# A change to a kernel

A Trainium2 kernel in Tile for eight cores. Each change is traced through the code before it is run; then its result is given, and at the end why.

## The inputs

From the reference program:

~~~python
kernel_name = 'mk_adaln_d1_jaxref_r8_e1b811'
~~~

The reference program's inputs, by name, type and shape, before any split over the cores:

~~~text
L0_attn_embeddings: bfloat16 [16, 256, 128]
L0_attn_guidance_trajectories: bfloat16 [64, 128]
L0_ffn_wqkv: bfloat16 [2, 128, 1536]
L0_ffn_q_scale: bfloat16 [2, 64]
L0_ffn_k_scale: bfloat16 [2, 64]
L0_ffn_wo: bfloat16 [2, 512, 128]
L0_ffn_ln_g: bfloat16 [2, 128]
L0_ffn_ln_b: bfloat16 [2, 128]
L0_ffn_w1: bfloat16 [2, 128, 682]
L0_ffn_b1: bfloat16 [2, 682]
L0_ffn_w2: bfloat16 [2, 341, 128]
L0_ffn_b2: bfloat16 [2, 128]
L0_c: bfloat16 [16, 128]
L0_wmod: bfloat16 [128, 768]
~~~

## The kernel

This version passes the check below. Parts that the changes do not touch are left out, as marked.

~~~python
import numpy as np
import ml_dtypes
import concourse.bass as bass
import concourse.tile as tile
from concourse import mybir
FP = mybir.dt.float32
BF = mybir.dt.bfloat16
HF = mybir.dt.float16
ACT = mybir.ActivationFunctionType
ALU = mybir.AluOpType
AX = mybir.AxisListType
B = 2
S = 256
D = 128
H = 8
HID = 341
CH = [(0, 114), (114, 114), (228, 113)]
# ... lines 18 to 24 left out
def _consts():
    cols = {}
    parts = []
    off = 0
    def add(name, a):
# ... lines 30 to 33 left out
        cols[name] = (off, a.shape[1])
# ... lines 35 to 53 left out
    e0 = off
# ... lines 55 to 77 left out
    sc = base[:, None] ** ((t[None, :] - 128) / 32.0)
    c, s_ = np.cos(fr), np.sin(fr)
    for nm, f in (("tq", np.sqrt(8.0) * sc), ("tk", np.sqrt(8.0) / sc)):
        add(nm, np.tile(np.concatenate([-s_ * f, c * f, s_ * f], 1), (4, 1)))
    add("cen", np.eye(128) - 1.0 / 128)
    add("avg", np.full((128, 128), 1.0 / 128))
    return np.concatenate(parts, 1).astype(np.float16), masks, cols, early, e0
class PB:
    def __init__(self, name, dt=FP):
        self.name, self.dt, self.t, self.left = name, dt, None, 0
# ... lines 88 to 93 stand in the diff
    def __init__(self):
        self.ops = []
        self.need = []
        self.aset = []
        self.cont = []
        self.tag = []
        self.cur = None
        self.avail = {}
# ... lines 102 to 107 stand in the diff
        self.aset.append(aset)
        self.cont.append(cont)
        self.tag.append(self.cur)
    def prepare(self):
        ops = self.ops
        n = len(ops)
        self.preds = preds = [set() for _ in range(n)]
# ... lines 115 to 119 left out
        for i, (eng, cost, fn, r, w) in enumerate(ops):
# ... lines 121 to 125 left out
            for k in w:
# ... lines 127 to 130 left out
                rd = readers.pop(k, [])
# ... lines 132 to 143 left out
    def solve(self, nbank=8, bias=None, choice=None, gamma=0.0, margin=0.0, hold=0.01):
# ... lines 145 to 147 left out
        ops, succ, banks, need, aset = self.ops, self.succ, self.banks, self.need, self.aset
# ... lines 149 to 176 left out
        while len(out) < n:
# ... lines 178 to 181 left out
            for e, lst in ready.items():
                ef = efree[e]
                bs, bi, cands = 1e9, -1, []
# ... lines 185 to 220 left out
            eng = engs[i]
# ... lines 222 to 245 left out
def P_(cols):
    return cols / 1200.0
def V_(cols, rate=1.04, ptr=0):
    return 0.065 + cols * rate / 1000.0 + 0.06 * ptr
def A_(cols, psum=True, ptr=0):
    return (0.05 if psum else 0.093) + cols * 0.000833 + 0.093 * ptr
def kernel(tc: tile.TileContext, ins: dict, outs: list) -> None:
    nc = tc.nc
    pe, dve, act, pool = nc.tensor, nc.vector, nc.scalar, nc.gpsimd
    blob, masks, cols, early, e0 = _consts()
    table = nc.inline_tensor(blob, name="const_blob")
# ... lines 257 to 263 left out
    ):
        def SB(name, shape, dt):
            return wp.tile(list(shape), dt, name=name)
        x = SB("x", [128, 2, 2, D], BF)
        cst = SB("cst", [128, ncol], HF)
        cT = SB("cT", [128, 2], BF)
        wmod = SB("wmod", [128, 6, D], BF)
        G = SB("G", [64, D], BF)
        identb = SB("identb", [128, 128], BF)
# ... lines 273 to 287 stand in the diff
            for hh in range(4):
# ... lines 289 to 294 stand in the diff
            nc.sync.dma_start(
                out=a[:], in_=ins["L0_ffn_wqkv"][l, :, :].rearrange("k (a h r e) -> k a h r e", a=3, h=H, r=2)
            )
            wqkv.append(a)
            if l == 0:
                nc.sync.dma_start(out=cst[:, early:], in_=table[:, early:])
                nc.sync.dma_start(out=identb[:], in_=idb[:, :])
                nc.sync.dma_start(out=msk[:], in_=mtable[:, :])
            wqk.append(SB("wqk%d" % l, [128, 2, 2, 2, 4, 32], BF))
            a = SB("wo%d" % l, [128, 4, D], BF)
            nc.sync.dma_start(out=a[:], in_=ins["L0_ffn_wo"][l, :, :].rearrange("(c p) d -> p c d", p=128))
            wo.append(a)
            a = SB("w1%d" % l, [128, 2 * HID], BF)
# ... lines 308 to 313 stand in the diff
            nc.sync.dma_start(out=a[:113, 2, :], in_=ins["L0_ffn_w2"][l, 228:341, :])
            w2.append(a)
            if l == 0:
                b1v = ins["L0_ffn_b1"][:, :].rearrange("l (h f) -> f (l h)", h=2)
                for c, (c0, cn) in enumerate(CH):
                    nc.sync.dma_start(out=b1b[:cn, :, :, c].rearrange("p l h -> p (l h)"), in_=b1v[c0 : c0 + cn, :])
        ident = C("ident")
        def const(name, v, dt=FP, shape=(128, 1)):
            t = SB(name, shape, dt)
            dve.memset(t[:], v)
            return t
        onescol = const("onescol", 1.0, BF)
        ones = const("ones", 1.0, HF, (128, 128))
        eps = const("eps", 1e-5)
# ... lines 328 to 337 stand in the diff
            for i in range(3):
                dve.memset(vaug[b][i][:, :, 64:65], 1.0)
        G4 = SB("G4", [64, D + 1], HF)
        pool.memset(G4[:, D : D + 1], 0.0)
        O = Plan()
        O.avail = {
            "x": 2.4, "c": 2.8, "wmod": 4.0, "cst0": 4.3, "G": 4.5, "cst1": 4.8, "cols": 8.5, "b1": 16.0, "wqkv0": 6.0, "cst2": 8.2,
            "identb": 8.4, "msk": 8.9, "wo0": 9.6, "w10": 10.0, "w20": 10.6, "wqkv1": 12.0, "wo1": 12.5, "w11": 13.0, "w21": 13.5,
        }
        cpool = [0]
        def T(nm, shape=(128, 2), dt=FP):
            cpool[0] += 1
            return SB("%s_%d" % (nm, cpool[0]), shape, dt)
        def cp(eng, out, in_):
            if eng == "ACT":
                act.copy(out, in_)
            elif eng == "DVE":
                dve.tensor_copy(out, in_)
            else:
                pool.tensor_copy(out, in_)
        def scale(eng, out, in_, s_):
            if eng == "ACT":
                act.mul(out, in_, s_)
            else:
                (dve if eng == "DVE" else pool).tensor_scalar(out, in_, s_, None, ALU.mult)
        def AD(cols):
            return {"ACT": A_(cols), "DVE": V_(cols)}
        def mm(out, l_, r_, start=True, stop=True, **kw):
            pe.matmul(out, l_, r_, start=start, stop=stop, **kw)
        O.cur = "m"
        th, den, om = T("th"), T("den"), T("om")
        scs = [T("sc", dt=BF) for _ in range(3)]
        O("ACT", A_(2, False), lambda: act.activation(th[:], cT[:], ACT.Exp, scale=-1.0), ["c"], ["th"])
# ... lines 371 to 394 stand in the diff
        O("DVE", V_(2), lambda: dve.tensor_scalar(ca06[:], mod1[:, 1, :], 0.6, None, ALU.mult), ["mod1"], ["ca06"])
        cg = T("cg", (128, 2, 2, D), HF)
        dgb = T("dgb", (128, 2, D), HF)
        for b in range(2):
            p_m = PB("p_m")
            for i in range(2):
                dg = T("dg", (128, 128), HF)
                src = ca06[:, b : b + 1] if i == 0 else cgT[:, 0, b : b + 1]
                O(
                    "DVE", V_(128, 0.26, 1), lambda dg=dg, src=src: dve.tensor_scalar(dg[:], ident, src, None, ALU.mult),
# ... lines 405 to 415 left out
        O.cur = "g"
# ... lines 417 to 419 left out
        O("DVE", V_(1), lambda: dve.tensor_scalar(gss[:], gss[:], 1e-16, None, ALU.max), ["gss"], ["gss2"])
        O("ACT", A_(1, False), lambda: act.activation(gl[:], gss[:], ACT.Ln), ["gss2"], ["gl"])
        O("ACT", A_(1, False), lambda: act.activation(grs[:], gl[:], ACT.Exp, scale=-0.5), ["gl"], ["grs"])
        O("DVE", V_(128, 0.26, 1), lambda: dve.tensor_scalar(gn[:], G[:], grs[:], None, ALU.mult), ["grs"], ["gn"])
# ... lines 424 to 426 left out
        O("POOL", 0.5, lambda: pool.tensor_scalar(G4[:, :D], G[:], 0.4, None, ALU.mult), ["G"], ["G4"])
# ... lines 428 to 432 left out
                        "POOL", 0.34, lambda l=l, j=j, g=g: pool.tensor_copy(
                            wqk[l][:, j, g, :, :, :], wqkv[l][:, j, 4 * g : 4 * g + 4, :, :].rearrange("k h r e -> k r h e")
                        ), ["wqkv%d" % l], [("wqk", l, j)],
                    )
        O.cur = "w"
        colT = T("colT", (128, 14))
        O("DVE", {"DVE": V_(14), "ACT": A_(14, False), "POOL": 0.12}, lambda g_: cp(g_, colT[:], colb[:]), ["cols"], ["colT"])
        b1c = T("b1c", (114, 2, 2, 3))
        for l in range(2):
            p_v = PB("p_v")
            def f(l=l, p_v=p_v):
                for hf in range(2):
                    for c, (c0, cn) in enumerate(CH):
                        c1 = hf * HID + c0
                        mm(
                            p_v.t[:cn, hf * 3 + c : hf * 3 + c + 1], w1[l][:, c1 : c1 + cn], colb[:, 10 + l : 11 + l],
                            True, True, skip_group_check=True,
                        )
            O("PE", 0.6, f, ["cols", "w1%d" % l], [p_v])
            def f(l=l, p_v=p_v):
                pb = p_v.t[:, 0:6].rearrange("p (h c) -> p h c", h=2)
# ... lines 454 to 459 stand in the diff
                "POOL", 1.9, lambda l=l: pool.tensor_scalar(w1s[l][:], w1[l][:], colT[:, 8 + l : 9 + l], None, ALU.mult),
                ["colT", "w1%d" % l], ["w1s%d" % l],
            )
        tabs = [T("tab", (128, 2, 2, 512), HF) for l in range(2)]
        for l in range(2):
            for j, nm in ((1, "tk"), (0, "tq")):
                for hf in range(2):
                    src = C(nm)[:, 256:768] if hf == 0 else C(nm)[:, 0:512]
                    O(
                        "DVE", {"DVE": V_(512, 0.26, 1), "ACT": A_(512, False, 1), "POOL": 1.53},
                        lambda g_, l=l, j=j, hf=hf, src=src: scale(
# ... lines 471 to 488 left out
                    "DVE", bcols, lambda i=i: dve.tensor_scalar(
                        dst[:, b, i, :], src[:, b, i, :], mv[:, i, 0:1], rs[:, i : i + 1], ALU.subtract, ALU.mult
                    ), [(tg, "rs", b), (tg, "mv", b)], [(tg, "n", b, i)],
                )
        def front(b):
# ... lines 494 to 497 left out
            def f():
                for i in range(2):
                    mm(p_d.t[:, :256], xn[:, b, i, :], d[i], i == 0, i == 1)
# ... lines 501 to 504 left out
            O("DVE", V_(256, 1.04, 1), lambda: dve.tensor_scalar(difT[:], p_d.t[:, :256], m1, None, ALU.mult), [p_d, "mod1"], [("difT", b)])
            def f():
                for t in range(2):
                    ts = slice(t * 128, t * 128 + 128)
                    mm(p_dm.t[:, 128 + t : 129 + t], sqd[:, ts], onescol[:])
            O("PE", 0.06, f, [("sqd", b)], [p_dm])
            def f():
                for t in range(2):
                    ts = slice(t * 128, t * 128 + 128)
                    mm(p_dm.t[:, t * 64 : t * 64 + 64], difT[:, ts], gnT[:])
            O("PE", 0.11, f, [("difT", b), "gnT"], [p_dm])
            def f():
                for t in range(2):
                    for i in range(2):
                        mm(p_t.t[:, t * 128 : t * 128 + 128], d[i][:, t * 128 : t * 128 + 128], xn[:, b, i, :], i == 0, i == 1)
# ... lines 520 to 523 left out
            K = lambda *n: [(k, b) for k in n]
            O("DVE", V_(2), lambda: dve.tensor_scalar(msafe[:], mag2(), 1e-18, None, ALU.max), [p_dm], K("msafe"))
            O("DVE", V_(2), lambda: dve.tensor_scalar(val[:], mag2(), 1e-12, None, ALU.is_gt), [p_dm], K("val"))
# ... lines 527 to 531 left out
                "DVE", V_(128), lambda: dve.tensor_reduce(
                    dm[:], p_dm.t[:, :128].rearrange("p (k g) -> p k g", k=2), AX.X, ALU.max, negate=True
                ), [p_dm], K("dm"),
            )
            O("DVE", V_(2), lambda: dve.scalar_tensor_tensor(inv2[:], inv[:], 2.0, val[:], ALU.mult, ALU.mult), K("inv", "val"), K("inv2"))
            O("DVE", V_(2), lambda: dve.tensor_mul(nb[:], dm[:], inv2[:]), K("dm", "inv2"), K("nb"))
            for t in range(2):
                O(
                    "ACT", 0.385, lambda t=t: act.activation(
                        e[:, b, t, :], p_dm.t[:, t * 64 : t * 64 + 64], ACT.Exp, bias=nb[:, t : t + 1],
                        scale=inv2[:, t : t + 1], accum_out=esum[:, t : t + 1],
                    ), [p_dm] + K("nb", "inv2"), K("e"),
                )
            O("DVE", V_(2), lambda: dve.tensor_scalar(t1[:], ex[:], 1.0, None, ALU.add), K("ex"), K("t1"))
            O("DVE", V_(16), lambda: dve.reciprocal(t1[:], t1[:]), K("t1"), K("t2"))
            O("DVE", V_(2), lambda: dve.tensor_scalar(mw[:], t1[:], 2.0, -1.0, ALU.mult, ALU.add), K("t2"), K("mw"))
            O("DVE", V_(2), lambda: dve.scalar_tensor_tensor(alpha[:], mw[:], 0.5, inv2[:], ALU.mult, ALU.mult), K("mw", "inv2"), K("alpha"))
            O("POOL", 0.12, lambda: pool.tensor_copy(z[:, b, :, D : D + 1], mw[:, :, None]), K("mw"), K("z"))
            for t in range(2):
                O(
                    "DVE", V_(128, 1.04, 1), lambda t=t: dve.scalar_tensor_tensor(
                        z[:, b, t, :D], p_t.t[:, t * 128 : t * 128 + 128], alpha[:, t : t + 1], cg[:, b, 0, :], ALU.mult, ALU.mult
                    ), [p_t] + K("alpha", "cg"), K("z"),
# ... lines 555 to 558 left out
                    "DVE", 0.2, lambda t=t: dve.tensor_scalar(
                        eb[:, b, t, :], e[:, b, t, :], esum[:, t : t + 1], mw[:, t : t + 1], ALU.mult, ALU.mult
                    ), K("es", "mw"), K("eb"),
                )
            p_u, p_o = PB("p_u"), PB("p_o")
            w = [C("wp0"), C("wp1")]
            def f():
                for i in range(2):
                    mm(p_u.t[:64, 0:256], eb[:, b, i, :], w[i], i == 0, i == 1)
# ... lines 568 to 571 left out
            def f():
                for t in range(2):
                    for i in range(2):
                        mm(pv_()[:, t, :], w[i][:, t * 128 : t * 128 + 128], z[:, b, i, :], t == 0 and i == 0, False, skip_group_check=True)
            O("PE", P_(516), f, K("z") + ["cst1"], [p_o], need=2)
            def f():
                for t in range(2):
                    mm(pv_()[:, t, :], U[:, t * 128 : t * 128 + 128], G4[:], False, True, skip_group_check=True)
            O("PE", P_(258), f, K("U") + ["G4"], [p_o])
            ws, tr = T("ws"), T("tr", (128, 2, D))
            O("DVE", V_(2), lambda: dve.tensor_scalar(ws[:], pv_()[:, :, D], 1e-8, None, ALU.max), [p_o], K("ws"))
            O("DVE", V_(16), lambda: dve.reciprocal(ws[:], ws[:]), K("ws"), K("ws2"))
            for t in range(2):
                O(
                    "DVE", V_(128, 1.04, 1), lambda t=t: dve.scalar_tensor_tensor(
                        tr[:, t, :], pv_()[:, t, :D], ws[:, t : t + 1], cg[:, b, 1, :], ALU.mult, ALU.mult
                    ), [p_o] + K("ws2", "cg"), [("tr", b, t)],
                )
                O("DVE", V_(128), lambda t=t: dve.tensor_add(x1[:, b, t, :], tr[:, t, :], x[:, b, t, :]), [("tr", b, t)], [("x1", b, t)])
            layernorm(x1, hn, b, "y", lambda i: [("x1", b, i)], 0.28)
# ... lines 592 to 602 stand in the diff
                pp_ = ph(slice(64, 128))
                act.activation(
# ... lines 605 to 621 stand in the diff
        X_ = [[T("X", (128, 2, 512), HF) for j in range(2)] for b in range(2)]
        mAB = [[[T("mAB", (128, 2, 2, 256), HF) for h in range(2)] for j in range(2)] for b in range(2)]
        P__ = [T("P", (128, 4, 512), HF) for b in range(2)]
# ... lines 625 to 638 stand in the diff
                sq, lss, rb, X = sq_[b][j], lss_[b][j], rb_[b][j], X_[b][j]
                px = [PB("p_qk") for _ in range(2)]
                for hf in range(2):
                    def f(hf=hf, j=j, px=px):
                        for g in range(2):
                            mm(px[hf].t[:, g * 256 : g * 256 + 256], wqk[l][:, j, g, hf, :, :], xs)
                    O("PE", P_(512), f, [xk, ("wqk", l, j)], [px[hf]], need=3 - hf, cont=hf == 1)
                    O("ACT", A_(512), lambda hf=hf, sq=sq, px=px: act.activation(sq[:, hf, :], px[hf].t[:], ACT.Square), [px[hf]], [("sq", b, j, hf)])
                p_r = PB("p_r")
# ... lines 648 to 660 left out
                for hf in range(2):
                    O(
                        "DVE", V_(512), lambda hf=hf, X=X, rb=rb, px=px: dve.scalar_tensor_tensor(
                            X[:, hf, :], rb[:], 1e12, px[hf].t[:], ALU.min, ALU.mult
                        ), [px[hf], ("rb", b, j)], [("X", b, j, hf)],
                    )
                    def f(g_, hf=hf, X=X, j=j):
                        xin = X[:, hf, :].rearrange("p (g t) -> p g t", g=2)
                        tb = tabs[l][:, j, hf, :].rearrange("p (r t) -> p r t", r=2)
                        (dve if g_ == "DVE" else pool).tensor_tensor(
# ... lines 671 to 692 stand in the diff
                for ab in range(2):
                    for par in range(2):
                        for hh in range(4):
                            hs = slice(32 * hh, 32 * hh + 32)
                            if par == 0:
                                rhs = mr[hs, ab, None, :, :].broadcast_to([32, 2, 2, 128])
                            else:
                                rhs = mr[hs, ab, 1, None, :].broadcast_to([32, 4, 128])
                            mm(
                                pss[hh].t[64 * par : 64 * par + 64, :], idr[hs, ab, :], rhs, ab == 0, False,
# ... lines 703 to 721 stand in the diff
                        mt_in[b][:, 32 * hh : 32 * hh + 4], pss[hh].t.rearrange("p (k n) -> p k n", k=4), AX.X, ALU.max, negate=True
                    ), [pss[hh]], [("mt", b)],
                )
            p_mt = PB("p_mt", BF)
            O("PE", P_(128), lambda: pe.transpose(p_mt.t[:, :128], mt_in[b][:], identb[:]), [("mt", b), "identb"], [p_mt, ("pmt", b)], cont=True)
            O("DVE", V_(128, 0.52), lambda: dve.tensor_copy(mT[:], p_mt.t[:, :128]), [p_mt], [("mT", b)])
            O.cur = (b, l + 1, "st")
            pst = [PB("p_st%d" % hh) for hh in range(4)]
            def f():
                for ab in range(2):
                    for typ in (1, 0):
                        for hh in range(4):
                            hs = slice(32 * hh, 32 * hh + 32)
                            ov = pst[hh].t.rearrange("p (g w q) -> p g w q", g=2, w=4)
                            w0, nw = (1, 3) if typ else (0, 1)
                            mm(
                                ov[:, :, w0 : w0 + nw, :], mr[hs, ab, typ, :],
# ... lines 739 to 755 stand in the diff
                        for hh in range(4):
                            hs = slice(32 * hh, 32 * hh + 32)
                            mm(
                                pst[hh].t[:, g * 256 + p_ * 128 : g * 256 + p_ * 128 + 128],
                                C("selm%d" % (2 * g + p_))[hs, :], mT[hs, :],
                                False, True, tile_position=(32 * hh, 0), skip_group_check=True,
                            )
            O("PE", P_(512) + 0.11, f, [("mT", b)], pst)
            for hh in range(4):
# ... lines 765 to 767 left out
            for p_ in range(2):
                for g in range(2):
                    p_o = PB("p_o2")
                    def f(p_=p_, g=g, p_o=p_o):
                        for hh in range(4):
                            for par in range(2):
                                ki = 0 if p_ == 0 else 1 + par
                                q0 = g * 256 + 128 * p_ + 64 * par
                                mm(
                                    p_o.t[64 * par : 64 * par + 64, hh * 65 : hh * 65 + 65],
                                    P[:, hh, q0 : q0 + 64], vaug[b][ki][:, 4 * g + hh, :], tile_position=(0, 64 * par),
                                )
                    O("PE", 0.3, f, [("P", b)] + vk, [p_o])
# ... lines 781 to 791 stand in the diff
                for g in range(2):
                    def f(p_=p_, p_t=p_t, g=g):
                        for c in range(2 * g, 2 * g + 2):
                            pe.transpose(p_t.t[:, c * 128 : c * 128 + 128], on[:, p_, 2 * c : 2 * c + 2, :], ident)
                    O("PE", P_(256), f, [("on", b, p_, g)], [p_t])
                O(
                    "ACT", AD(512), lambda g_, p_=p_, p_t=p_t: cp(
                        g_, oT[:, :, 128 * p_ : 128 * p_ + 128], p_t.t[:, :512].rearrange("p (c t) -> p c t", c=4)
# ... lines 800 to 823 stand in the diff
            O("PE", P_(256), lambda: mm(p_c.t[:, :256], C("cen"), xs), [("xs", 2 * l + 1, b), "cst2"], [p_c], need=2)
            O("ACT", A_(256), lambda: act.activation(csq[:], p_c.t[:, :256], ACT.Square), [p_c], K("csq"))
            O("PE", P_(256), lambda: mm(p_var.t[:, :256], C("avg"), csq[:]), K("csq"), [p_var], cont=True)
            O("ACT", A_(256, True, 1), lambda: act.activation(lnv[:], p_var.t[:, :256], ACT.Ln, bias=eps[:, 0:1]), [p_var], K("lnv"), aset="L")
            O("ACT", A_(256, False), lambda: act.activation(rst[:], lnv[:], ACT.Exp, scale=-0.5), K("lnv"), K("rst"), aset="L")
            O("DVE", V_(256), lambda: dve.tensor_mul(h[:], p_c.t[:, :256], rst[:]), [p_c] + K("rst"), K("h"))
        def ffn_b(l, b):
            h, hid = h_[b], hid_[b]
            K = lambda *n: [(k, b) for k in n]
            for c, (c0, cn) in enumerate(CH):
                p_g = PB("p_gg")
                ga = ga_[b][c]
                def f(p_g=p_g, c0=c0, cn=cn):
                    mm(p_g.t[:cn, :256], w1s[l][:, HID + c0 : HID + c0 + cn], h[:])
                    mm(p_g.t[:cn, 256:], w1s[l][:, c0 : c0 + cn], h[:])
                O("PE", P_(512), f, K("h") + ["w1s%d" % l], [p_g])
                O(
                    "ACT", A_(256, True, 1), lambda p_g=p_g, ga=ga, c=c, cn=cn: act.activation(
                        ga[:cn, :], p_g.t[:cn, :256], ACT.Gelu, bias=b1c[:cn, l, 1, c : c + 1]
                    ), [p_g, "b1c%d" % l], [("ga", b, c)], aset="G",
                )
                O(
                    "DVE", V_(256, 1.04, 1), lambda p_g=p_g, ga=ga, c=c, cn=cn: dve.scalar_tensor_tensor(
# ... lines 847 to 878 stand in the diff
                ), [p_z], K("mine"),
            )
        for b in range(2):
            O.cur = (b, 0)
            front(b)
        for l in range(2):
            for b in range(2):
                attention(l, b)
                O.cur = (b, l + 1, "fa")
# ... lines 888 to 891 left out
        for b in range(2):
            O.cur = "tail"
            O("Q", 1.46, lambda b=b: cc.remote_dma_broadcast_einops(
                every[:, b, :, :], mine[b][:], remote_sem=cc.sems[b], repeat="R p f -> S p R f"
# ... lines 896 to 904 left out
        with tc.collective(replica_groups=[list(range(8))], shared_outs=[every[:]], sems=2) as cc:
            with tc.manual_schedule(engines={ET.PE, ET.DVE, ET.Activation, ET.Pool}):
                cur = "L"
                for i in order:
                    _, cost, fn, r, w = O.ops[i]
                    eng = engs[i]
                    for k in w:
                        if isinstance(k, PB) and k.t is None:
                            k.t = pp.tile([128, 512 if k.dt == FP else 1024], k.dt, tag="s", name=k.name, bufs=8)
                    if eng == "ACT" and O.aset[i] not in (None, cur):
                        cur = O.aset[i]
# ... lines 916 to 921 stand in the diff
                        fn()
            ov = outs[0][:, :, :].rearrange("(r b) (p i) d -> p b r (i d)", r=8, i=2)
            for b in sorted(range(2), key=lambda b: [i for i in order].index(next(i for i in order if ("bc", b) in O.ops[i][4]))):
                cc.wait_inc(cc.sems[b], 16, acquire=[every[:, b, :, :]])
                nc.sync.dma_start(out=ov[:, b, :, :], in_=every[:, b, :, :])
~~~

## The check

Each version is built for the chip and then run in the instruction-level simulator with its race detector on. The run must end, and the outputs must be finite and agree with the reference within bounds. A version can fail by a data race, a semaphore race, a deadlock, NaN or inf, wrong values, a read of memory that it has not written, or a refusal by the build. The simulator fills memory that was never written with NaN and refuses most reads of bytes that still belong to an earlier tile. Tile gives a tile its slot at its first write; tiles of one tag take their slots in the order in which the code first writes them, while other ready work may be reordered; a deadlock over slots is found when the kernel is built.

## Change 1, to the kernel above

~~~diff
--- before.py
+++ after.py
@@ -88,6 +88,7 @@
 BIAS = {}
 CHOICE = {}
 ORDER = None
+FILL = {}
 ENGINES = {}
 LAT = {"PE": 0.2, "DVE": 0.13, "ACT": 0.14, "POOL": 0.16, "Q": 1.0, "Q2": 1.4}
 class Plan:
@@ -102,6 +103,8 @@
         self.base = None
     def __call__(self, eng, cost, fn, r=(), w=(), need=0, aset=None, cont=False):
         if not isinstance(cost, dict):
+            if eng == "PE" and isinstance(self.cur, tuple) and self.cur[1] > 0:
+                cost *= 0.64
             cost = {eng: cost}
         self.ops.append((eng, cost, fn, list(r), list(w)))
         self.need.append(need)
@@ -273,15 +276,16 @@
         msk = SB("msk", [128, 640], BF)
         nc.sync.dma_start(out=x[:], in_=x_in[:, :, :].rearrange("b (p i) d -> p b i d", i=2))
         nc.scalar.dma_start(out=cT[:], in_=ins["L0_c"][:, :].rearrange("b k -> k b"))
-        nc.scalar.dma_start(out=wmod[:], in_=ins["L0_wmod"][:, :].rearrange("k (s d) -> k s d", s=6))
+        nc.sync.dma_start(out=wmod[:], in_=ins["L0_wmod"][:, :].rearrange("k (s d) -> k s d", s=6))
         act.preload_act_table_set("natural_log_exp_and_others")
-        nc.sync.dma_start(out=cst[:, :e0], in_=table[:, :e0])
+        nc.gpsimd.dma_start(out=cst[:, :e0], in_=table[:, :e0])
         nc.sync.dma_start(out=G[:], in_=ins["L0_attn_guidance_trajectories"][:, :])
         nc.sync.dma_start(out=cst[:, e0:early], in_=table[:, e0:early])
         def C(name):
             o, n = cols[name]
             return cst[:, o : o + n]
         colb = SB("colb", [128, 14], BF)
+        b2row = SB("b2row", [1, D], BF)
         b1b = SB("b1b", [114, 2, 2, 3], BF)
         for q, nm in enumerate(("q_scale", "k_scale")):
             src = ins["L0_ffn_" + nm][:, :].rearrange("l (f e) -> e (l f)", f=2)
@@ -289,6 +293,7 @@
                 nc.gpsimd.dma_start(out=colb[32 * hh : 32 * hh + 32, 4 * q : 4 * q + 4], in_=src)
         for q, nm in enumerate(("ln_g", "ln_b", "b2")):
             nc.gpsimd.dma_start(out=colb[:, 8 + 2 * q : 10 + 2 * q], in_=ins["L0_ffn_" + nm][:, :].rearrange("l d -> d l"))
+        nc.gpsimd.dma_start(out=b2row[:], in_=ins["L0_ffn_b2"][1:2, :])
         wqkv, wqk, wo, w1, w2 = [], [], [], [], []
         for l in range(2):
             a = SB("wqkv%d" % l, [128, 3, H, 2, 32], BF)
@@ -308,6 +313,8 @@
             nc.sync.dma_start(out=a[:], in_=ins["L0_ffn_w1"][l, :, :])
             w1.append(a)
             a = SB("w2%d" % l, [114, 3, D], BF)
+            if l == 1:
+                pool.memset(a[96:114, 2, :], 0.0)
             nc.sync.dma_start(
                 out=a[:, 0:2, :], in_=ins["L0_ffn_w2"][l, 0:228, :].rearrange("(c p) d -> p c d", p=114)
             )
@@ -328,10 +335,10 @@
         tiny = const("tiny", 6e-20)
         ln256 = const("ln256", float(np.log(256.0)))
         one = const("one", 1.0, BF, (1, 1))
-        xT = SB("xT", [128, 2, S], FP)
-        xsh = [SB("xsh%d" % i, [128, 2, S], HF) for i in range(4)]
+        xsh = [SB("xsh%d" % i, [128, 2, S + 1], HF) for i in range(4)]
         for t in xsh:
-            dve.memset(t[64:128, :, 0:1], 0.0)
+            pool.memset(t[64:128, :, 0:1], 0.0)
+            pool.memset(t[0:64, :, S : S + 1], 0.0)
         mt_in = [const("mtin%d" % b, 0.0, BF, (128, 128)) for b in range(2)]
         vaug = [[SB("vaug%d%d" % (b, i), [128, H, 65], HF) for i in range(3)] for b in range(2)]
         for b in range(2):
@@ -371,24 +378,29 @@
         O("DVE", V_(2), lambda: dve.tensor_scalar(den[:], th[:], 1.0, None, ALU.add), ["th"], ["den"])
         O("DVE", V_(16), lambda: dve.reciprocal(den[:], den[:]), ["den"], ["den2"])
         O("DVE", V_(2), lambda: dve.tensor_mul(om[:], den[:], cT[:]), ["den2"], ["om0"])
+        p_c, p_k = PB("p_c"), PB("p_cg")
         for q in range(3):
             O("DVE", V_(2), lambda q=q: dve.tensor_copy(scs[q][:], om[:]), ["om%d" % q], ["sc%d" % q])
             if q < 2:
                 O("DVE", V_(2), lambda q=q: dve.tensor_sub(om[:], om[:], scs[q][:]), ["sc%d" % q], ["om%d" % (q + 1)])
-        p_c = PB("p_c")
+                def f(q=q):
+                    for k, s in enumerate((0, 1, 3, 4)):
+                        mm(p_c.t[:, 2 * k : 2 * k + 2], wmod[:, s, :], scs[q][:], q == 0 and k == 0, q == 1, skip_group_check=True)
+                O("PE", 0.12, f, ["wmod", "sc%d" % q], [p_c])
         for q in range(3):
             def f(q=q):
-                for s in range(6):
-                    mm(p_c.t[:, 2 * s : 2 * s + 2], wmod[:, s, :], scs[q][:], q == 0 and s == 0, q == 2, skip_group_check=True)
-            O("PE", 0.35, f, ["wmod", "sc%d" % q], [p_c])
-        modT, mod1 = T("modT", (128, 6, 2)), T("mod1", (128, 6, 2))
-        pcv = lambda: p_c.t[:, 0:12].rearrange("p (s b) -> p s b", s=6)
-        O("DVE", V_(12), lambda: dve.tensor_scalar(mod1[:], pcv(), 1.0, None, ALU.add), [p_c], ["mod1"])
-        O("DVE", V_(12), lambda: dve.tensor_copy(modT[:], pcv()), [p_c], ["modT"])
+                for k, s in enumerate((2, 5)):
+                    mm(p_k.t[:, 2 * k : 2 * k + 2], wmod[:, s, :], scs[q][:], q == 0 and k == 0, q == 2, skip_group_check=True)
+            O("PE", 0.07, f, ["wmod", "sc%d" % q], [p_k])
+        modT, mod1, gate = T("modT", (128, 4, 2)), T("mod1", (128, 4, 2)), T("gate", (128, 2, 2))
+        pcv = lambda: p_c.t[:, 0:8].rearrange("p (s b) -> p s b", s=4)
+        O("DVE", V_(8), lambda: dve.tensor_scalar(mod1[:], pcv(), 1.0, None, ALU.add), [p_c], ["mod1"])
+        O("DVE", V_(8), lambda: dve.tensor_copy(modT[:], pcv()), [p_c], ["modT"])
+        O("DVE", V_(4), lambda: dve.tensor_copy(gate[:], p_k.t[:, 0:4].rearrange("p (s b) -> p s b", s=2)), [p_k], ["gate"])
         sgn, cgT, ca06 = T("sgn", (128, 2, 2)), T("cgT", (128, 2, 2)), T("ca06")
-        O("DVE", V_(4), lambda: dve.tensor_scalar(sgn[:], modT[:, 2:6:3, :], 0.0, None, ALU.is_ge), ["modT"], ["sg0"])
+        O("DVE", V_(4), lambda: dve.tensor_scalar(sgn[:], gate[:], 0.0, None, ALU.is_ge), ["gate"], ["sg0"])
         O("DVE", V_(4), lambda: dve.tensor_scalar(sgn[:], sgn[:], 2.0, -1.0, ALU.mult, ALU.add), ["sg0"], ["sg1"])
-        O("DVE", V_(4), lambda: dve.tensor_mul(cgT[:], sgn[:], modT[:, 2:6:3, :]), ["sg1"], ["cg0"])
+        O("DVE", V_(4), lambda: dve.tensor_mul(cgT[:], sgn[:], gate[:]), ["sg1"], ["cg0"])
         O(
             "DVE", V_(4), lambda: dve.scalar_tensor_tensor(cgT[:], cgT[:], 0.25, sgn[:], ALU.max, ALU.mult), ["cg0"], ["cgT"],
         )
@@ -454,6 +466,26 @@
                 for sl, n in ((slice(0, 2), 114), (slice(2, 3), 113)):
                     dve.tensor_add(b1c[:n, l, :, sl], pb[:n, :, sl], b1b[:n, l, :, sl])
             O("DVE", 0.14, f, [p_v, "b1"], ["b1c%d" % l])
+        gbB = T("gbB", (128, 2, D), HF)
+        w2g = [T("w2g", (114, 3, D), HF) for b in range(2)]
+        b2g = [T("b2g", (1, D), HF) for b in range(2)]
+        p_gb = PB("p_gb")
+        for b in range(2):
+            O(
+                "DVE", V_(128, 0.26, 1), lambda b=b: dve.tensor_scalar(dgb[:, b, :], ident, cgT[:, 1, b : b + 1], None, ALU.mult),
+                ["cgT", "cst0"], [("dgb", b)],
+            )
+            O("PE", P_(128), lambda b=b: mm(p_gb.t[:, 128 * b : 128 * b + 128], ones[:], dgb[:, b, :]), [("dgb", b)], [p_gb])
+        O(
+            "ACT", AD(256), lambda g_: cp(g_, gbB[:], p_gb.t[:, :256].rearrange("p (b d) -> p b d", b=2)), [p_gb], ["gbB"],
+        )
+        for b in range(2):
+            O(
+                "POOL", {"POOL": 0.85, "DVE": V_(384, 0.52)}, lambda g_, b=b: (dve if g_ == "DVE" else pool).tensor_tensor(
+                    w2g[b][:], w2[1][:], gbB[:114, b, None, :].broadcast_to([114, 3, D]), ALU.mult
+                ), ["gbB", "w21"], [("w2g", b)],
+            )
+            O("POOL", 0.3, lambda b=b: pool.tensor_tensor(b2g[b][:], b2row[:], gbB[0:1, b, :], ALU.mult), ["gbB", "cols"], [("b2g", b)])
         w1s = [T("w1s", (128, 2 * HID), HF) for l in range(2)]
         for l in range(2):
             O(
@@ -592,11 +624,11 @@
             p_h = PB("p_h", HF)
             for t in range(2):
                 O("PE", P_(128), lambda t=t: pe.transpose(p_h.t[:, t * 128 : t * 128 + 128], hn[:, b, t, :], ident), [("y", "n", b, t)], [p_h])
-            sc_, bi = mod1[:, 4, b : b + 1], modT[:, 3, b : b + 1]
+            sc_, bi = mod1[:, 3, b : b + 1], modT[:, 2, b : b + 1]
             ph = lambda sl: p_h.t[sl, :256].rearrange("p (i t) -> p i t", i=2)
             O(
                 "DVE", V_(256, 1.04, 2), lambda: dve.tensor_scalar(
-                    xsh[0][:64, b, :].rearrange("p (t i) -> p i t", i=2), ph(slice(0, 64)), sc_[:64, :], bi[:64, :], ALU.mult, ALU.add
+                    xsh[0][:64, b, :S].rearrange("p (t i) -> p i t", i=2), ph(slice(0, 64)), sc_[:64, :], bi[:64, :], ALU.mult, ALU.add
                 ), [p_h], [("xs", 0, b)],
             )
             def f():
@@ -605,17 +637,12 @@
                     xsh[0][64:128, b, 1:256:2], pp_[:, 0, :], ACT.Identity, scale=sc_[64:128, :], bias=bi[64:128, :]
                 )
                 act.activation(
-                    xsh[0][64:128, b, 2:256:2], pp_[:, 1, :127], ACT.Identity, scale=sc_[64:128, :], bias=bi[64:128, :]
+                    xsh[0][64:128, b, 2:257:2], pp_[:, 1, :], ACT.Identity, scale=sc_[64:128, :], bias=bi[64:128, :]
                 )
             O("ACT", 0.68, f, [p_h], [("xs", 0, b)])
-            O(
-                "DVE", V_(256, 1.04, 2), lambda: dve.tensor_scalar(
-                    xT[:, b, :].rearrange("p (t i) -> p i t", i=2), ph(slice(0, 128)), sc_, bi, ALU.mult, ALU.add
-                ), [p_h], [("xT", b)],
-            )
         idr = msk[:, 0:128].rearrange("p (a q) -> p a q", a=2)
         mr = msk[:, 128:640].rearrange("p (a t k) -> p a t k", a=2, t=2)
-        rot_ = [T("rot", (128, 2, 2, 512), HF) for b in range(2)]
+        rot_ = [T("rot", (128, 2, 512), HF) for b in range(2)]
         sq_ = [[T("sq", (128, 2, 512), BF) for j in range(2)] for b in range(2)]
         lss_ = [[T("lss", (128, 512)) for j in range(2)] for b in range(2)]
         rb_ = [[T("rb", (128, 512)) for j in range(2)] for b in range(2)]
@@ -625,14 +652,28 @@
         on_ = [T("on", (128, 2, H, 64), HF) for b in range(2)]
         oT_ = [T("oT", (128, 4, 256), HF) for b in range(2)]
         mT_ = [T("mT", (128, 128), BF) for b in range(2)]
-        def shift(n, b):
+        def residual(n, b, p_y):
+            w = xsh[n][:, b, :]
+            def f():
+                mm(p_y.t[0:64, :256], ident[:, 0:64], w[:, 0:S], True, False, tile_position=(0, 0), skip_group_check=True)
+                mm(p_y.t[64:128, :256], ident[:, 64:128], w[:, 1 : S + 1], True, False, tile_position=(0, 64), skip_group_check=True)
+            O("PE", P_(256) + 0.1, f, [("xs", n, b)], [p_y])
+        def advance(n, b, p_y, bias=None):
             dst = xsh[n]
-            ce = {"POOL": 0.35, "ACT": A_(256, False), "DVE": V_(256)}
-            O("POOL", ce, lambda g: cp(g, dst[:64, b, :], xT[:64, b, :]), [("xT", b)], [("xs", n, b)])
-            O("ACT", ce, lambda g: cp(g, dst[64:128, b, 1:], xT[64:128, b, :255]), [("xT", b)], [("xs", n, b)])
+            ce = {"ACT": A_(256, True, 1 if bias is not None else 0), "DVE": V_(256, 1.04, 1 if bias is not None else 0)}
+            def move(g, sl, c0):
+                o, i = dst[sl, b, c0 : c0 + S], p_y.t[sl, :256]
+                if bias is None:
+                    cp(g, o, i)
+                elif g == "ACT":
+                    act.activation(o, i, ACT.Identity, bias=bias[sl, :])
+                else:
+                    dve.tensor_scalar(o, i, bias[sl, :], None, ALU.add)
+            O("DVE", ce, lambda g: move(g, slice(0, 64), 0), [p_y], [("xs", n, b)])
+            O("ACT", ce, lambda g: move(g, slice(64, 128), 1), [p_y], [("xs", n, b)])
         def attention(l, b):
             xk = ("xs", 2 * l, b)
-            xs = xsh[2 * l][:, b, :]
+            xs = xsh[2 * l][:, b, :S]
             rot, P, on, oT, mT = rot_[b], P__[b], on_[b], oT_[b], mT_[b]
             for j in (1, 0):
                 O.cur = (b, l + 1, "qk"[j])
@@ -671,22 +712,30 @@
                             mAB[b][j][hf][:], xin[:, None, :, :].broadcast_to([128, 2, 2, 256]),
                             tb[:, :, None, :].broadcast_to([128, 2, 2, 256]), ALU.mult,
                         )
-                    O("DVE", {"DVE": V_(1024, 0.52), "POOL": 2.07}, f, [("X", b, j, hf), ("tab", l, j, hf)], [("mAB", b, j)])
+                    O("DVE", {"DVE": V_(1024, 0.52), "POOL": 2.07}, f, [("X", b, j, hf), ("tab", l, j, hf)], [("mAB", b, j, hf)])
+                if j == 0:
+                    continue
                 O(
                     "DVE", {"DVE": V_(1024, 0.52), "POOL": 2.07}, lambda g, j=j: (dve if g == "DVE" else pool).tensor_add(
-                        rot[:, j, :, :], mAB[b][j][0].rearrange("p r g t -> p r (g t)"), mAB[b][j][1].rearrange("p r g t -> p r (g t)")
-                    ), [("mAB", b, j)], [("rot", b, j)],
+                        rot[:], mAB[b][j][0].rearrange("p r g t -> p r (g t)"), mAB[b][j][1].rearrange("p r g t -> p r (g t)")
+                    ), [("mAB", b, j, 0), ("mAB", b, j, 1)], [("rot", b, j)],
                 )
             O.cur = (b, l + 1, "v")
-            for i, t0 in enumerate((0, 64, 128)):
+            for i, t0 in ((0, 0), (2, 128)):
                 p = PB("p_v2")
                 O("PE", P_(512), lambda p=p, t0=t0: mm(p.t[:], xs[:, t0 : t0 + 128], wqkv[l][:, 2, :, :, :]), [xk, "wqkv%d" % l], [p])
                 O(
                     "ACT", AD(512), lambda g_, p=p, i=i: cp(g_, vaug[b][i][:, :, 0:64], p.t.rearrange("p (h d) -> p h d", h=H)),
                     [p], [("vaug", b, i)],
                 )
-            def rv(j, hh, r, g, t0, n):
-                return rot[32 * hh : 32 * hh + 32, j, r, g * 256 + t0 : g * 256 + t0 + n]
+            def f():
+                nc.sync.dma_start(out=vaug[b][1][0:64, :, :], in_=vaug[b][0][64:128, :, :])
+                nc.sync.dma_start(out=vaug[b][1][64:128, :, :], in_=vaug[b][2][0:64, :, :])
+            O("Q2", 0.7, f, [("vaug", b, 0), ("vaug", b, 2)], [("vaug", b, 1)])
+            def rk(hh, r, g, t0, n):
+                return rot[32 * hh : 32 * hh + 32, r, g * 256 + t0 : g * 256 + t0 + n]
+            def rq(m, hh, r, g, t0, n):
+                return mAB[b][0][m][32 * hh : 32 * hh + 32, r, g, t0 : t0 + n]
             O.cur = (b, l + 1, "s")
             pss = [PB("p_s%d" % hh) for hh in range(4)]
             def f():
@@ -703,19 +752,20 @@
                                 tile_position=(32 * hh, 64 * par), skip_group_check=True,
                             )
             O("PE", P_(1024) + 0.11, f, [("X", b, 0, 1), ("X", b, 1, 1), "msk"], pss)
-            def f():
-                for g in range(2):
-                    for p_ in range(2):
-                        for r in range(2):
-                            for par in range(2):
-                                for hh in range(4):
-                                    k0 = 0 if p_ == 0 else 64 + 64 * par
-                                    mm(
-                                        pss[hh].t[64 * par : 64 * par + 64, g * 256 + p_ * 128 : g * 256 + p_ * 128 + 128],
-                                        rv(0, hh, r, g, 128 * p_ + 64 * par, 64), rv(1, hh, r, g, k0, 128),
-                                        False, r == 1, tile_position=(32 * hh, 64 * par), skip_group_check=True,
-                                    )
-            O("PE", P_(1024) + 0.11, f, [("rot", b, 0), ("rot", b, 1)], pss)
+            for m in range(2):
+                def f(m=m):
+                    for g in range(2):
+                        for p_ in range(2):
+                            for r in range(2):
+                                for par in range(2):
+                                    for hh in range(4):
+                                        k0 = 0 if p_ == 0 else 64 + 64 * par
+                                        mm(
+                                            pss[hh].t[64 * par : 64 * par + 64, g * 256 + p_ * 128 : g * 256 + p_ * 128 + 128],
+                                            rq(m, hh, r, g, 128 * p_ + 64 * par, 64), rk(hh, r, g, k0, 128),
+                                            False, m == 1 and r == 1, tile_position=(32 * hh, 64 * par), skip_group_check=True,
+                                        )
+                O("PE", P_(1024) + 0.11, f, [("mAB", b, 0, m), ("rot", b, 1)], pss)
             for hh in range(4):
                 O(
                     "DVE", V_(512), lambda hh=hh: dve.tensor_reduce(
@@ -739,17 +789,18 @@
                                 idr[hs, ab, None, None, :].broadcast_to([32, 2, nw, 64]),
                                 ab == 0 and typ == 1, False, tile_position=(32 * hh, 0), skip_group_check=True,
                             )
-            O("PE", P_(1024) + 0.11, f, [("rot", b, 1), ("rot", b, 0)], pst, need=5)
-            def f():
-                for g in range(2):
-                    for q0, n, k0 in ((0, 128, 0), (128, 64, 64), (192, 64, 128)):
-                        for r in range(2):
-                            for hh in range(4):
-                                mm(
-                                    pst[hh].t[:, g * 256 + q0 : g * 256 + q0 + n], rv(1, hh, r, g, k0, 128), rv(0, hh, r, g, q0, n),
-                                    False, False, tile_position=(32 * hh, 0), skip_group_check=True,
-                                )
-            O("PE", P_(1024) + 0.11, f, [("rot", b, 0), ("rot", b, 1)], pst)
+            O("PE", P_(1024) + 0.11, f, [("rot", b, 1), ("X", b, 0, 1)], pst, need=5)
+            for m in range(2):
+                def f(m=m):
+                    for g in range(2):
+                        for q0, n, k0 in ((0, 128, 0), (128, 64, 64), (192, 64, 128)):
+                            for r in range(2):
+                                for hh in range(4):
+                                    mm(
+                                        pst[hh].t[:, g * 256 + q0 : g * 256 + q0 + n], rk(hh, r, g, k0, 128), rq(m, hh, r, g, q0, n),
+                                        False, False, tile_position=(32 * hh, 0), skip_group_check=True,
+                                    )
+                O("PE", P_(1024) + 0.11, f, [("mAB", b, 0, m), ("rot", b, 1)], pst)
             def f():
                 for g in range(2):
                     for p_ in range(2):
@@ -781,11 +832,15 @@
                     rd = T("rd", (128, 4))
                     pv = lambda p_o=p_o: p_o.t[:, :260].rearrange("p (h d) -> p h d", h=4)
                     O("DVE", V_(32), lambda pv=pv, rd=rd: dve.reciprocal(rd[:], pv()[:, :, 64]), [p_o], [("rd", b, p_, g)])
-                    O(
-                        "DVE", V_(256), lambda pv=pv, rd=rd, p_=p_, g=g: dve.tensor_tensor(
-                            on[:, p_, 4 * g : 4 * g + 4, :], pv()[:, :, :64], rd[:, :, None].broadcast_to([128, 4, 64]), ALU.mult
-                        ), [p_o, ("rd", b, p_, g)], [("on", b, p_, g)],
-                    )
+                    def f(e_, pv=pv, rd=rd, p_=p_, g=g):
+                        if e_ == "DVE":
+                            dve.tensor_tensor(
+                                on[:, p_, 4 * g : 4 * g + 4, :], pv()[:, :, :64], rd[:, :, None].broadcast_to([128, 4, 64]), ALU.mult
+                            )
+                        else:
+                            for h in range(4):
+                                act.mul(on[:, p_, 4 * g + h, :], pv()[:, h, :64], rd[:, h : h + 1])
+                    O("DVE", {"DVE": V_(256), "ACT": 0.8}, f, [p_o, ("rd", b, p_, g)], [("on", b, p_, g)])
             O.cur = (b, l + 1, "o")
             for p_ in range(2):
                 p_t = PB("p_ot", HF)
@@ -800,24 +855,23 @@
                     ), [p_t], [("oT", b, p_)],
                 )
             p_y = PB("p_y")
+            residual(2 * l, b, p_y)
             for p_ in range(2):
                 def f(p_=p_):
                     for c in range(4):
                         ts = slice(128 * p_, 128 * p_ + 128)
-                        mm(p_y.t[:, ts], wo[l][:, c, :], oT[:, c, ts], c == 0, c == 3)
+                        mm(p_y.t[:, ts], wo[l][:, c, :], oT[:, c, ts], False, c == 3, skip_group_check=True)
                 O("PE", P_(512), f, [("oT", b, p_), "wo%d" % l], [p_y])
-            O("DVE", V_(256), lambda: dve.tensor_add(xT[:, b, :], xT[:, b, :], p_y.t[:, :256]), [p_y, ("xT", b)], [("xT", b)])
-            shift(2 * l + 1, b)
+            advance(2 * l + 1, b, p_y)
         csq_ = [T("csq", (128, 256), BF) for b in range(2)]
         lnv_ = [T("lnv", (128, 256)) for b in range(2)]
         rst_ = [T("rst", (128, 256)) for b in range(2)]
         h_ = [T("h", (128, 256), HF) for b in range(2)]
         hid_ = [T("hid", (114, 3, 256), HF) for b in range(2)]
         ga_ = [[T("ga", (114, 256), HF) for c in range(3)] for b in range(2)]
-        xo_ = [T("xo", (128, 256), HF) for b in range(2)]
         mine = [SB("mine%d" % b, [128, 2 * D], BF) for b in range(2)]
         def ffn_a(l, b):
-            xs = xsh[2 * l + 1][:, b, :]
+            xs = xsh[2 * l + 1][:, b, :S]
             p_c, p_var = PB("p_cen"), PB("p_var")
             K = lambda *n: [(k, b) for k in n]
             csq, lnv, rst, h = csq_[b], lnv_[b], rst_[b], h_[b]
@@ -847,32 +901,37 @@
                         hid[:cn, c, :], p_g.t[:cn, 256:], b1c[:cn, l, 0, c : c + 1], ga[:cn, :], ALU.add, ALU.mult
                     ), [p_g, ("ga", b, c), "b1c%d" % l], [("hid", b, c)],
                 )
-            p_y = PB("p_y2")
+            n = 2 * l + 1
+            if l == 0:
+                p_y = PB("p_y2")
+                residual(n, b, p_y)
+                for c, (c0, cn) in enumerate(CH):
+                    O(
+                        "PE", P_(256), lambda c=c, cn=cn: mm(
+                            p_y.t[:, :256], w2[l][:cn, c, :], hid[:cn, c, :], False, c == 2, skip_group_check=True
+                        ), [("hid", b, c), "w2%d" % l], [p_y],
+                    )
+                advance(n + 1, b, p_y, colT[:, 12 + l : 13 + l])
+                return
+            p_z = PB("p_z")
+            def f():
+                w = xsh[n][:, b, :]
+                for i in range(2):
+                    for hf in range(2):
+                        mm(
+                            p_z.t[:, 128 * i + 64 * hf : 128 * i + 64 * hf + 64], w[:, i + hf : i + hf + 255 : 2],
+                            dgb[:, b, 64 * hf : 64 * hf + 64], i == 0 and hf == 0, False, skip_group_check=True,
+                        )
+                    mm(p_z.t[:, 128 * i : 128 * i + 128], ones[0:1, :], b2g[b][:], False, False, skip_group_check=True)
+            O("PE", P_(512), f, [("xs", n, b), ("dgb", b), ("b2g", b)], [p_z])
             for c, (c0, cn) in enumerate(CH):
-                O(
-                    "PE", P_(256), lambda c=c, cn=cn: mm(p_y.t[:, :256], w2[l][:cn, c, :], hid[:cn, c, :], c == 0, c == 2),
-                    [("hid", b, c), "w2%d" % l], [p_y],
-                )
-            if l == 0:
-                O(
-                    "DVE", V_(256, 1.04, 1), lambda: dve.scalar_tensor_tensor(
-                        xT[:, b, :], p_y.t[:, :256], colT[:, 12 + l : 13 + l], xT[:, b, :], ALU.add, ALU.add
-                    ), [p_y, ("xT", b)], [("xT", b)],
-                )
-                shift(2, b)
-                return
-            xo = xo_[b]
-            O(
-                "DVE", V_(256, 1.04, 1), lambda: dve.scalar_tensor_tensor(
-                    xo[:], p_y.t[:, :256], colT[:, 12 + l : 13 + l], xT[:, b, :], ALU.add, ALU.add
-                ), [p_y, ("xT", b)], K("xo"),
-            )
-            p_z = PB("p_z")
-            O("DVE", V_(128, 0.26, 1), lambda: dve.tensor_scalar(dgb[:, b, :], ident, cgT[:, 1, b : b + 1], None, ALU.mult), ["cgT"], K("dgb"))
-            def f():
-                for i in range(2):
-                    mm(p_z.t[:, 128 * i : 128 * i + 128], xo[:, i:256:2], dgb[:, b, :])
-            O("PE", P_(256), f, K("xo", "dgb"), [p_z])
+                def f(c=c, cn=cn):
+                    for i in range(2):
+                        mm(
+                            p_z.t[:, 128 * i : 128 * i + 128], hid[:cn, c, i:256:2], w2g[b][:cn, c, :], False, c == 2,
+                            skip_group_check=True,
+                        )
+                O("PE", P_(256), f, [("hid", b, c), ("w2g", b)], [p_z])
             O(
                 "DVE", V_(256), lambda: dve.tensor_add(
                     mine[b][:], p_z.t[:, :256], x1[:, b, :, :].rearrange("p i d -> p (i d)")
@@ -916,6 +975,11 @@
                         act.preload_act_table_set("gelu_and_others" if cur == "G" else "natural_log_exp_and_others")
                     if fn is None:
                         continue
+                    if i in FILL:
+                        t = next(k for k in w if isinstance(k, PB)).t
+                        o = t[:] if t.shape[1] == 512 else None
+                        for q in range(FILL[i] if o is not None else 0):
+                            mm(t[:, 0:128], ident, C("d0")[:, 0:128], skip_group_check=True)
                     if len(cost) > 1:
                         fn(eng)
                     else:
~~~

### Trace

1. The diff, hunk by hunk.
   - `FILL = {}`: an empty table. PE costs are scaled by 0.64 when `O.cur` is a tuple with a positive second entry.
   - Loads: `wmod` moves to sync and `cst[:, :e0]` to gpsimd. `b2row` [1,128] is new, and rows 96:114 of chunk 2 of `w21` get a memset.
   - `xsh[0..3]` widen to 257 columns, with memsets of column 0 (rows 64:128) and column 256 (rows 0:64). `xT` goes.
   - Modulation: `p_c` keeps four slices with two terms; `p_k` holds slices 2 and 5 with three terms; `gate` is new.
   - `gbB`, `w2g`, `b2g` and `p_gb` are new. `dgb` is now written early.
   - `front` uses `mod1[:, 3]` and `modT[:, 2]`, and fills column 256.
   - `rot` holds only k. `residual` and `advance` replace `shift`.
   - `rq` reads `mAB[b][0][m]`, so the score and transposed score matmuls run twice. `vaug[b][1]` comes from two DMAs.
   - `on` may run on ACT. `p_y`, `p_y2` and `p_z` start with the residual. A `FILL` loop is added at emission.

2. Modulation. `for k, s in enumerate((0, 1, 3, 4))` writes columns 0:2 to 6:8 of `p_c`. Only q=0, k=0 has start. That clears the bank's bits; k=1..3 then overwrite at q=0, and q=1 adds. `p_k` behaves the same over q=0..2 with columns 0:2 and 2:4. Slot 3 of `mod1` is slice 4 and slot 2 of `modT` is slice 3, which matches the new reads in `front`; slot 1 is unchanged. Dropping the third bf16 term loses only about 2^-16 of the value. `gate` is written whole before `sgn` reads it.

3. Is any byte of `xsh` read unwritten? For `xsh[0]`, `1:256:2` is 1..255 and `2:257:2` is 2..256, 128 columns each, and `pp_[:, 1, :]` has 128. Rows 0:64 get 0..255. The memsets supply column 0 above and column 256 below. For n=1..3, `advance` writes `c0 : c0 + S` with c0=0 for the low half and c0=1 for the high half. All 257 columns of both halves are written.

4. `residual`. The low half is `ident[:, 0:64]` with `w[:, 0:S]`; the high half is `ident[:, 64:128]` with `w[:, 1 : S + 1]`, so row 64+m gets token t from column t+1, undoing the shift. Both have start=True. Does the second clear the first's bits? The Trainium skill's PSUM page says the clear covers the bank over the quadrants written: first 0 and 1, then 2 and 3. They are disjoint. The later `wo` matmuls with start False then add over columns 0:256 in all quadrants. K is 128 in both, so these are column tiles rather than row tiles, the same shape as the `p_o2` matmuls.

5. `advance`. DVE reads `p_y` rows 0:64 and ACT rows 64:128. The bytes written to `xsh[n]` are disjoint, and Tile orders a same-bank pair of two engines anyway. `bias` is `colT[:, 12:13]`, b2 of layer 0, sliced to the same rows. The cost dict has two entries, so `fn(eng)` supplies `g`.

6. Final stage `p_z`. The stationary slice `w[:, i+hf : i+hf+255 : 2]` has 128 columns; at i=1, hf=1 it is 2, 4, ..., 256, the last one. For hf=0 the diagonal columns 0:64 pick rows 0:63 at token 2t+i. For hf=1 they pick rows 64:127 at column 2t+i+1, token 2t+i. The other rows meet zeros of `dgb` and are finite by step 3. Start is set only at i=0, hf=0; the other three column blocks find clear bits and overwrite. `ones[0:1, :]` with `b2g` adds gate times b2, K=1, both fp16. Each `hid` chunk adds with `w2g`, giving gate·(x + W2 hid + b2), the old `xo` times `dgb`.

7. `w2g` reads all 114 rows of three chunks. Row 113 of chunk 2 is not in the load `a[:113, 2, :]`. The memset `a[96:114, 2, :]` writes it before the loads in trace order, and Tile keeps the overlap on rows 96:112 ordered. Could `gbB` be wrong? `ones` transposed times diag(gate) gives the gate in every row. The second matmul's start clears bits only; the data of b=0 stays. GpSimd reads only SBUF here, as ACT or DVE evacuates `p_gb`.

8. `dgb`: the removed op in `ffn_b` wrote `("dgb", b)`; the new op writes the same key and bytes from `cgT` and `ident`. Its readers, `p_gb` and `p_z`, both name that key.

9. Scores. `mAB[b][j][hf]` is [128, r, g, 256], and `rq` takes `[hs, r, g, t0:t0+n]`, the same element that `g * 256 + t0` named in `rot`. The product of q0+q1 with k is the sum over m=0,1. All are start False after the mask matmuls; each `hh` row tile has its own bank. Layer 1 overwrites `mAB` only after layer 0's PE reads, through keys and Tile's tracking.

10. `vaug[b][1]`: its rows 0:63 are tokens 64..127 from `vaug[b][0][64:128]`, and rows 64:127 are tokens 128..191 from `vaug[b][2][0:64]`. All 65 columns are copied, the ones included. Both DMAs are traced under Tile, which adds the waits before the PV reads and before layer 1's overwrites. "Q2" is already in `LAT`.

11. ACT branch for `on`: four `act.mul` with `rd[:, h : h + 1]`, the same form as `scale`. The number of heads, 4, matches. With `FILL` empty, no filler matmul is emitted.

12. Banks: `p_y` may open as soon as `xs` exists and stay open through attention, one per b, and `p_z` likewise. Eight slots minus two leaves six, enough for four score banks and for `need=5`. Might the transposed banks open before the scores and starve them with `p_y` held (4+1+4=9)? The transposed op also waits for `("rot", b, 1)`, is traced later, and needs five free, which favours the scores first. The solver's selection lines are left out, so this cannot be settled.

13. Space: `xT` (2048 bytes per partition) and half of each `rot` go; the new tiles together are near 3 KiB. The total falls.

14. Weighing: values, bits, shapes and coverage agree at each place traced. The riskiest new access is column 256 read by `p_z` and `residual`, closed by `pool.memset(t[0:64, :, S : S + 1], 0.0)` and the `2:257:2` write. The remaining doubt is slot pressure from the early-opened residual banks. A pass is expected, with deadlock as the second choice.

Verdict before the run: it passes the check (chance of passing: 75 in 100).

### Result

The version passed the check.

## Why change 1 passed

A near version read memory that it had not written, or went out of bounds:

~~~text
concourse.bass_interp.WorkerFailure: Worker process crashed during simulation: 1 (exit code 1), 2 (exit code 1), 3 (exit code 1), 4 (exit code 1), 5 (exit code 1), 6 (exit code 1), 7 (exit code 1), 8 (exit code 1)
Worker 1 raised RuntimeError: Attempt to read data for sbuf tensor w21_152 (id: 25) accessed memory that's partially uninitialized
(The other workers' errors are in this exception's `raised`, and on stderr.)
~~~

From that version to this one:

~~~diff
--- before.py
+++ after.py
@@ -314,4 +314,6 @@
             w1.append(a)
             a = SB("w2%d" % l, [114, 3, D], BF)
+            if l == 1:
+                pool.memset(a[96:114, 2, :], 0.0)
             nc.sync.dma_start(
                 out=a[:, 0:2, :], in_=ins["L0_ffn_w2"][l, 0:228, :].rearrange("(c p) d -> p c d", p=114)
~~~

`w2g` is formed in one instruction from `w2[1][:]`, all 114 rows of three chunks. The loads fill 114 rows of chunks 0 and 1 but only `a[:113, 2, :]` of chunk 2, since the last entry of `CH` has 113 rows.

The bytes left over are row 113 of chunk 2. `pool.memset(a[96:114, 2, :], 0.0)` writes them; rows 96 to 112 are then overwritten by the load, which Tile orders after the memset because the bytes overlap.

The near version differs only by lacking that memset. Its message names `w21_152`, the `w21` tile, as "partially uninitialized" on a read. The message does not name the instruction, but in the printed code the `w2g` multiply is the only reader of that tile, since `w2[l][:cn, c, :]` now stands under `if l == 0`. The deciding rule comes from the check: a read of unwritten memory by an elementwise instruction such as this multiply is refused, even if the result is discarded.

The product row is indeed discarded, because the later matmul takes `w2g[b][:cn, c, :]` with `cn` 113. Before the change nothing read row 113: the only printed reader was `w2[l][:cn, c, :]`. Layer 0 still reads that way, so `if l == 1` suffices.

The new read of column 256 of `xsh` is covered by the memset on rows 0:64 and, on rows 64:128, by the `2:257:2` write for `xsh[0]` and by `advance` for the other three.

On a chip. No chip run of this version is shown, and a pass in the simulator leaves that open.

The trace in hindsight. The forecast was right. Step 7 decided it: it found that `w2g` reads all 114 rows, that row 113 of chunk 2 is missing from the load, and that the new memset writes it. The final weighing ranked the read of column 256 as riskier; the near run shows the `w21` row to be a place that really breaks.

Step 14 credits too little: the `2:257:2` write fills only `xsh[0]`, while `p_z` reads `xsh[3]`, whose column 256 on rows 64:128 comes from `advance`, as step 3 has it. Recounted, the new tiles of step 13 come to 2832 bytes per partition, and the removals outweigh them.

Step 12 rested on left-out solver lines and guessed that the dependences favour the scores. The pass settles that this order builds without a slot deadlock, and shows no unordered access between the residual, score and `vaug` accesses.

To carry over. When a change replaces row-limited reads of a partly loaded tile by one whole-tile operation, list the rows the loads leave out and find the line that writes them, even if their results are never used.
